# A change to a kernel

A Trainium2 kernel in raw Bass. Each change is traced through the code before it is run; then its result is given, and at the end why.

## The inputs

The reference program's inputs, by name, type and shape:

~~~text
x: float32 [4, 512, 512]
ctx_512: float32 [4, 512, 128]
L0_xattn_W0: float32 [8, 128, 64]
L0_xattn_a_self0: float32 [8, 64]
L0_xattn_a_neigh0: float32 [8, 64]
L0_xattn_b0: float32 [8, 64]
L0_xattn_W1: float32 [8, 512, 64]
L0_xattn_a_self1: float32 [8, 64]
L0_xattn_a_neigh1: float32 [8, 64]
L0_xattn_b1: float32 [8, 64]
L0_ffn_Wr: float32 [512, 1]
L0_ffn_br: float32 [1]
L0_ffn_W1: float32 [512, 2048]
L0_ffn_b1: float32 [2048]
L0_ffn_W2: float32 [2048, 512]
L0_ffn_b2: float32 [512]
L1_xattn_Wq: float32 [2048, 512]
L1_xattn_w_kc_q: float32 [16, 128, 384]
L1_xattn_w_kc_kv: float32 [16, 128, 128]
L1_xattn_W_qr: float32 [16, 384, 64]
L1_xattn_W_kr: float32 [16, 128, 64]
L1_xattn_Wo: float32 [512, 2048]
L1_ffn_SU_ug: float32 [512]
L1_ffn_SU_dp: float32 [2048]
L1_ffn_Wscale_ug: float32 [4096]
L1_ffn_Wscale_dp: float32 [512]
L1_ffn_W_up: float32 [2048, 512]
L1_ffn_W_gate: float32 [2048, 512]
L1_ffn_W_down: float32 [512, 2048]
~~~

## The kernel

This version passes the check below. Parts that the changes do not touch are left out, as marked.

~~~python
from contextlib import ExitStack
import concourse.bass as bass
from concourse import mybir
ALU = mybir.AluOpType
ACT = mybir.ActivationFunctionType
AX = mybir.AxisListType
F32 = mybir.dt.float32
P = 128
B, N, D = 4, 512, 512
NT = N // P
T = B * NT
KD = D // P
# ... lines 13 to 24 left out
def layernorm_stats(dve, act, x_res, stats, mean_var, std, rstd, sems):
    stats_done, var_done, std_done, rstd_done = sems
    def on_vector(before=lambda t: None):
        for t in range(T):
            before(t)
            dve.bn_stats(stats[:, t, :], x_res[:, t, :]).then_inc(stats_done, 1)
        dve.wait_ge(stats_done, T)
        for t in range(T):
            dve.bn_aggr(mean_var[:, t, :], stats[:, t, :]).then_inc(stats_done, 1)
        dve.wait_ge(stats_done, 2 * T)
        dve.tensor_scalar(std[:, :], mean_var[:, :, 1], LN_EPS, None, ALU.add).then_inc(var_done, 1)
        dve.wait_ge(std_done, 1)
        dve.reciprocal(rstd[:, :], std[:, :]).then_inc(rstd_done, 1)
        dve.wait_ge(rstd_done, 1)
    def on_scalar():
        act.wait_ge(var_done, 1)
        act.activation(std[:, :], std[:, :], ACT.Sqrt).then_inc(std_done, 1)
    return on_vector, on_scalar
def gat_step(nc, sem, d, x_res, ident, ident_ready, ffn_w1, ffn_loaded):
    with ExitStack() as ctx:
        sb = lambda name, shape: ctx.enter_context(nc.sbuf_tensor(name, shape, F32))
        ps = lambda name, shape: ctx.enter_context(nc.psum_tensor(name, shape, F32))
        mean_var = sb("g_mean_var", [P, T, 2])
        std, rstd = sb("g_std", [P, T]), sb("g_rstd", [P, T])
        weights = [sb("g_w0", [P, 1, GH * GO]), sb("g_w1", [P, KD, GH * GO])]
        vectors = [sb("g_v0", [P, 1, 2 * GH]), sb("g_v1", [P, KD, 2 * GH])]
        a_rows = sb("g_a_rows", [P, 4, GH * GO])
        bias = sb("g_bias", [P, 2, GH * GO])
        ctx_in = sb("g_ctx_in", [P, B, N])
        ctx_t = sb("g_ctx_t", [P, 2, N])
        hidden_t = sb("g_hidden_t", [P, 2, GP, N])
        head_out, low = sb("g_head_out", [P, 2, NT, P]), sb("g_low", [P, N])
        mask = sb("g_mask", [P, 2, NT, N])
        row_min, mask_max = sb("g_row_min", [P, NT]), sb("g_mask_max", [P, NT])
        feat = sb("g_feat", [P, 2, NT, GH * GO])
        self_neigh = sb("g_self_neigh", [P, 2, NT, 2 * GH])
        self_part = sb("g_self_part", [P, 2, NT, GH])
        neigh_row = sb("g_neigh_row", [P, 2, N])
        NA, NE = 4, 5
        base = sb("g_base", [P, NA, N])
        expo = sb("g_expo", [P, NE, N])
        neg_max, sums, rsums = sb("g_neg_max", [P, 8]), sb("g_sums", [P, 2, NT, 2]), sb("g_rsums", [P, NT, 2])
        NS = 4
        probs_t = sb("g_probs_t", [P, NS, NT, P])
        product = low
        stats = head_out[:, 0, 0, 0:T * 6].rearrange("p (t s) -> p t s", t=T)
        neigh_ps = [ps(f"g_neigh_ps{i}", [P, N]) for i in range(2)]
        relu_ps = [ps(f"g_relu_ps{i}", [P, N]) for i in range(2)]
        turn_ps = [ps(f"g_turn_ps{i}", [P, N]) for i in range(2)]
        out_ps = [ps(f"g_out_ps{i}", [P, N]) for i in range(2)]
        x_loaded, w_loaded = sem("g_x_loaded"), sem("g_w_loaded")
        ctx_loaded, ctx_ready = sem("g_ctx_loaded"), sem("g_ctx_ready")
        ln_sems = [sem("g_stats_done"), sem("g_var_done"), sem("g_std_done"), sem("g_rstd_done")]
        product_done, vectors_ready = sem("g_product_done"), sem("g_vectors_ready")
        mask_step, parts_ready = sem("g_mask_step"), sem("g_parts_ready")
        neigh_filled, row_ready, base_ready = sem("g_neigh_filled"), sem("g_row_ready"), sem("g_base_ready")
        relu_ready, expo_ready, exp_done = sem("g_relu_ready"), sem("g_expo_ready"), sem("g_exp_done")
        rsum_ready = sem("g_rsum_ready")
        turned, turn_free = sem("g_turned"), sem("g_turn_free")
        attn_done, out_free = sem("g_attn_done"), sem("g_out_free")
        low_ready, low_exp, elu_ready = sem("g_low_ready"), sem("g_low_exp"), sem("g_elu_ready")
        x_added = sem("g_x_added")
        SEGMENTS = [(0, 0), (0, 1), (1, 0), (1, 1)]
        SEG = GH * NT
        TILES = len(SEGMENTS) * SEG
        HEADS, PAIRS = TILES // NT, TILES // (2 * NT)
        MASK_STEPS = 4 * NT + 1
        LAG = NT
        DIVIDE, LOW_EXP, ELU = 13, 14, 15
        def extras(i):
            segment, step = i // SEG, i % SEG
            found = []
            if step in (16, 24) and SEGMENTS[segment][0] == 0:
                found.append(("pair", segment, (step - 16) // 8))
            if step in (0, 8) and segment and SEGMENTS[segment - 1][0] == 0:
                found.append(("pair", segment - 1, 2 + step // 8))
            if segment + 1 < len(SEGMENTS):
                if step == 13:
                    found.append(("self", segment + 1, 0))
                if step in (15, 19, 23, 27):
                    found.append(("feature", segment + 1, (step - 15) // 4))
            return found
        order = [("self", 0, 0)] + [("feature", 0, t) for t in range(NT)]
        for i in range(TILES):
            order += [("tile", i // SEG, i % SEG)] + extras(i)
        USES = len(order)
        assert USES % 2 == 0
        def use_of(*use):
            return order.index(use)
        butterflies = DownButterflies(sem, d["down_t"], d["down_turned"], a_rows, sb)
        block = ctx.enter_context(nc.Block())
# ... lines 116 to 125 stand in the diff
            butterflies.load_and_store(sp)
        @block.gpsimd
        def _(pool):
            pool.sem_inc(base_ready, 8)
            with pool.Fori(0, B // 2) as p:
                for i in range(TILES):
                    head, (layer, graph) = i // NT, SEGMENTS[i // SEG]
                    pool.wait_ge(row_ready, p * HEADS + head + 1)
                    pool.wait_ge(expo_ready, p * TILES + i + 1)
                    pool.tensor_tensor(base[:, i % NA, :], mask[:, graph, i % NT, :], neigh_row[:, head % 2, :],
                                       ALU.add).then_inc(base_ready, 1)
                    if i % (2 * NT) == 2 * NT - 1:
                        step = i // (2 * NT)
                        butterflies.step(pool, 2 * p + step // butterflies.STEPS, step % butterflies.STEPS)
        @block.tensor
        def _(pe):
            pe.sem_inc(attn_done, NS)
            pe.wait_ge(ident_ready, 16)
            pe.wait_ge(vectors_ready, 2 + 2 * KD)
            with pe.Fori(0, B // 2) as p:
                def turn(u, pieces, source_ready):
                    pe.wait_ge(turn_free, p * USES + u + 1)
                    pe.wait_ge(*source_ready)
                    for c, piece in enumerate(pieces):
                        last = pe.transpose(turn_ps[u % 2][:, c * P:(c + 1) * P], piece, ident[:, :])
                    last.then_inc(turned, 1)
                def source(segment, c, t):
                    layer, graph = SEGMENTS[segment]
                    at = slice(t * P, (t + 1) * P)
                    return ctx_t[:, graph, at] if layer == 0 else hidden_t[:, graph, c, at]
# ... lines 156 to 225 left out
        def _(act):
            act.sem_inc(relu_ready, 8)
            for i, name in enumerate(("a_self0", "a_neigh0", "a_self1", "a_neigh1")):
                act.dma_start(a_rows[:, i, :], d[name].rearrange("h o -> (h o)").partition_broadcast(P)
                              ).then_inc(w_loaded, 16)
            act.dma_start(weights[0][:, 0, :], d["W0"]).then_inc(w_loaded, 16)
            act.dma_start(weights[1][:, :, :], d["W1"]).then_inc(w_loaded, 16)
            for i, name in enumerate(("b0", "b1")):
                act.dma_start(bias[:, i, :], d[name].rearrange("h o -> (h o)").partition_broadcast(P)
                              ).then_inc(w_loaded, 16)
            layernorm_stats(None, act, x_res, stats, mean_var, std, rstd, ln_sems)[1]()
            with act.Fori(0, B // 2) as p:
                def neighbour_row(head):
                    act.wait_ge(neigh_filled, p * HEADS + head + 1)
                    act.wait_ge(base_ready, p * TILES + NT * head + NT)
                    act.activation(neigh_row[:, head % 2, :], neigh_ps[head % 2][:, :], ACT.Copy, scale=SLOPE
                                   ).then_inc(row_ready, 1)
                neighbour_row(0)
                for i in range(TILES - SEG + LOW_EXP + 3 * 8 + 1):
                    if i < TILES:
                        segment, head, t = i // SEG, i // NT, i % NT
                        if i % SEG == 0:
                            act.wait_ge(parts_ready, p * len(SEGMENTS) + segment + 1)
                        act.wait_ge(expo_ready, p * TILES + i - 2 + 1 + NA)
                        act.activation(relu_ps[i % 2][:, :], neigh_ps[head % 2][:, :], ACT.Relu,
                                       bias=self_part[:, segment % 2, t, head % GH:head % GH + 1], scale=1.0 - SLOPE
                                       ).then_inc(relu_ready, 1)
                    if 1 <= i <= TILES:
                        n = i - 1
                        act.wait_ge(expo_ready, p * TILES + n + 1 + NA)
                        act.activation(expo[:, n % NE, :], expo[:, n % NE, :], ACT.Exp,
                                       bias=neg_max[:, n % 8:n % 8 + 1], scale=-1.0,
                                       accum_out=sums[:, n // 8 % 2, n % NT, n // NT % 2:n // NT % 2 + 1]
                                       ).then_inc(exp_done, 1)
                    if i % NT == 2 and i // NT + 1 < HEADS:
                        neighbour_row(i // NT + 1)
                    if i >= LOW_EXP and (i - LOW_EXP) % 8 == 0:
                        act.wait_ge(low_ready, p * PAIRS + (i - LOW_EXP) // 8 + 1)
                        act.activation(low[:, :], low[:, :], ACT.Exp).then_inc(low_exp, 1)
        @block.vector
        def _(dve):
            dve.sem_inc(expo_ready, NA)
# ... lines 268 to 274 stand in the diff
                    for side in range(2):
                        if n_products:
                            dve.wait_ge(vectors_ready, n_products)
                        dve.tensor_tensor(product[:, :], weights[layer][:, c, :], a_rows[:, 2 * layer + side, :],
                                          ALU.mult).then_inc(product_done, 1)
                        n_products += 1
                        dve.wait_ge(product_done, n_products)
                        dve.tensor_reduce(vectors[layer][:, c, side * GH:(side + 1) * GH],
                                          product[:, :].rearrange("p (h o) -> p h o", h=GH), AX.X, ALU.add
                                          ).then_inc(vectors_ready, 1)
            layernorm_stats(dve, None, x_res, stats, mean_var, std, rstd, ln_sems)[0](
                lambda t: dve.wait_ge(x_loaded, 16 * (t // NT + 1)) if t % NT == 0 else None)
            with dve.Fori(0, B // 2) as p:
                def mask_of(graph):
                    first = p * 2 * MASK_STEPS + graph * MASK_STEPS
                    tile = lambda t: bass.ds(p * 2 * NT + graph * NT + t, 1)
                    own = mask[:, graph, :, :]
                    def normed(t):
                        dve.tensor_scalar(own[:, t, :], x_res[:, tile(t), :].rearrange("p a c -> p (a c)"),
                                          mean_var[:, tile(t), 0], rstd[:, tile(t)], ALU.subtract, ALU.mult
                                          ).then_inc(mask_step, 1)
                    def complement(t):
                        dve.wait_ge(mask_step, first + NT)
                        dve.tensor_scalar(own[:, t, :], own[:, t, :], -1.0, 1.0, ALU.mult, ALU.add
                                          ).then_inc(mask_step, 1)
                    def smallest(t):
                        dve.wait_ge(mask_step, first + 2 * NT)
                        dve.tensor_reduce(row_min[:, t:t + 1], own[:, t, :], AX.X, ALU.min).then_inc(mask_step, 1)
                    def scaled(t):
                        if t == 0:
                            dve.wait_ge(mask_step, first + 3 * NT)
                            dve.tensor_scalar(mask_max[:, :], row_min[:, :], MASK_VAL, None, ALU.mult
                                              ).then_inc(mask_step, 1)
                            dve.wait_ge(mask_step, first + 3 * NT + 1)
                        dve.tensor_scalar(own[:, t, :], own[:, t, :], MASK_VAL, mask_max[:, t:t + 1],
                                          ALU.mult, ALU.subtract).then_inc(mask_step, 1)
                    return [(step, t) for step in (normed, complement, smallest, scaled) for t in range(NT)]
                def self_copy(segment):
                    u = use_of("self", segment, 0)
                    dve.wait_ge(turned, p * USES + u + 1)
                    columns = turn_ps[u % 2][:, 0:NT * 2 * GH].rearrange("p (t h) -> p t h", t=NT)
                    dve.tensor_scalar(self_part[:, segment % 2, :, :], columns[:, :, 0:GH], 1.0 - SLOPE, None,
                                      ALU.mult).then_inc(parts_ready, 1)
                    dve.tensor_copy(self_neigh[:, segment % 2, :, :], columns).then_inc(turn_free, 1)
# ... lines 319 to 345 left out
                def elu(pair):
# ... lines 347 to 350 left out
                    if layer == 1:
                        q = pair % GP
                        x_part = x_res[:, bass.ds(p * 2 * NT + graph * NT, NT), q * P:(q + 1) * P]
# ... lines 354 to 356 left out
                dve.tensor_copy(ctx_t[:, :, :], ctx_in[:, bass.ds(2 * p, 2), :]).then_inc(ctx_ready, 1)
# ... lines 358 to 468 left out
def routed_ffn_step(nc, sem, d, x_res, ident, ffn_w1, ffn_loaded, down_mixed):
    with ExitStack() as ctx:
        sb = lambda name, shape: ctx.enter_context(nc.sbuf_tensor(name, shape, F32))
# ... lines 472 to 474 left out
        stats, mean_var = sb("r_stats", [P, T, 6]), sb("r_mean_var", [P, T, 2])
        std, rstd = sb("r_std", [P, T]), sb("r_rstd", [P, T])
        wr_row, b2_row = sb("r_wr_row", [P, D]), sb("r_b2_row", [P, D])
        br, b1 = sb("r_br", [P, 1]), sb("r_b1", [P, KH])
        before, not_before = sb("r_before", [P, NT, N]), sb("r_not_before", [P, NT, N])
# ... lines 480 to 488 left out
        expo, weight = sb("r_expo", [P, PT]), sb("r_weight", [P, T])
        total, rtotal = sb("r_total", [P, 2]), sb("r_rtotal", [P, 2])
        onehot, onehot_t = sb("r_onehot", [P, PT, P]), sb("r_onehot_t", [P, T, P])
# ... lines 492 to 501 left out
        ln_sems = [sem("r_stats_done"), sem("r_var_done"), sem("r_std_done"), sem("r_rstd_done")]
# ... lines 503 to 524 left out
        def _(pool):
            for pair in range(2):
                for i in range(PT):
                    pool.wait_ge(y_ready, pair * PT + i + 1)
                    tile = pair * PT + i
                    pool.tensor_tensor(x_res[:, tile, :], x_res[:, tile, :], y[:, i, :], ALU.add
# ... lines 531 to 534 left out
        def _(pe):
# ... lines 536 to 585 left out
            for tile in range(T):
# ... lines 587 to 592 left out
        def _(act):
            layernorm_stats(None, act, x_res, stats, mean_var, std, rstd, ln_sems)[1]()
# ... lines 595 to 610 left out
        def _(dve):
            layernorm_stats(dve, None, x_res, stats, mean_var, std, rstd, ln_sems)[0]()
            dve.wait_ge(loaded, 16 * LOADS)
            for pair in range(2):
# ... lines 615 to 617 left out
                for i in range(PT):
                    tile = pair * PT + i
                    dve.tensor_scalar(y[:, i, :], x_res[:, tile, :], mean_var[:, tile, 0:1], rstd[:, tile:tile + 1],
# ... lines 621 to 669 left out
                for g in range(2):
                    at = (2 * pair + g) * NT
                    w = dve.tensor_scalar(weight[:, at:at + NT], expo[:, g * NT:(g + 1) * NT], rtotal[:, g:g + 1],
                                          None, ALU.mult)
                w.then_inc(total_step, 1)
                dve.wait_ge(gathered, pair + 1)
                dve.tensor_copy(fx_t[:, :, pair * P:(pair + 1) * P],
                                fx_ps[:, :].rearrange("p (c r) -> p c r", c=KD)).then_inc(fx_copied, 1)
                for half in range(2):
                    dve.wait_ge(turned, 2 * pair + half + 1)
                    at = pair * PT + half * NT
                    dve.tensor_copy(onehot_t[:, at:at + NT, :], turn_ps[half][:, :].rearrange(
                        "p (t n) -> p t n", t=NT)).then_inc(turn_copied, 1)
            for r in range(2):
                dve.wait_ge(out_filled, r + 1)
                dve.tensor_tensor(picks_out[:, r, :], row_ps[r][:, :], b2_row[:, :], ALU.add).then_inc(out_ready, 1)
            dve.wait_ge(total_step, 8)
            dve.wait_ge(y_added, T)
            for tile in range(T):
                dve.wait_ge(scattered, tile + 1)
                dve.scalar_tensor_tensor(x_res[:, tile, :], turn_ps[tile % 2][:, :], weight[:, tile:tile + 1],
                                         x_res[:, tile, :], ALU.mult, ALU.add).then_inc(x_updated, 1)
def cross_attention_step(nc, sem, d, x_res, ident):
    with ExitStack() as outer:
        F32R = mybir.dt.float32r
        HIGH, LOW = 0, 1
        keep = lambda name, shape, dt=F32: outer.enter_context(nc.sbuf_tensor(name, shape, dt))
        XP = XH // 2
        q_w = keep("x_q_w", [P, KD, XH * XR])
# ... lines 699 to 704 stand in the diff
            KC = DCQ // P
            wq = sb("x_wq", [P, 2, XH, P])
# ... lines 707 to 717 stand in the diff
            o_high, o_low = sem("x_o_high_done"), sem("x_o_low_done")
            block = ctx.enter_context(nc.Block())
            AP_, QP, OP = 2, KD * 2, XH
            wo_v = d["wo"]
            LOADS = 7
            @block.sync
            def _(sp):
                sp.dma_start(kcq_t[:, :, :, :], d["kcq"]).then_inc(a_loaded, 16)
                sp.dma_start(wqr[:, :, :, :], d["wqr"]).then_inc(a_loaded, 16)
                def load_q(c):
                    sp.dma_start(wq[:, c % 2, :, :], d["wq"][:, :, c * P:(c + 1) * P]).then_inc(q_loaded[c % 2], 16)
                def load_o(n):
                    at = 4 * (n % 2)
                    sp.dma_start(wo_t[:, at:at + 4, :], wo_v[:, 4 * n:4 * n + 4, :]).then_inc(o_loaded[n % 2], 16)
                load_q(0)
                load_q(1)
                sp.wait_ge(filled, AP_)
                load_o(0)
                for c in range(2, KD):
                    sp.wait_ge(filled, AP_ + 2 * (c - 1))
                    load_q(c)
                load_o(1)
                for n in range(2, XH // 4):
                    sp.wait_ge(filled, AP_ + QP + 4 * (n - 1))
                    load_o(n)
            @block.gpsimd
            def _(pool):
                steps = 0
                def step(ins):
# ... lines 747 to 750 left out
                pool.wait_ge(ctx_loaded, 16 * LOADS)
# ... lines 752 to 756 left out
            def _(pe):
# ... lines 758 to 769 left out
                                             start=(c == 0), stop=(c == KC - 1))
                    last.then_inc(filled, 1)
                    use += 1
                pe.wait_ge(copied, AP_)
                for c in range(KD):
                    pe.wait_ge(q_loaded[c % 2], 16 * (c // 2 + 1))
                    for half in range(2):
                        out = begin()
                        for i in range(8):
                            h = half * 8 + i
                            last = pe.matmul(out[:, i * XR:(i + 1) * XR], wq[:, c % 2, h, :],
                                             latent[:, h, :], start=True, stop=True)
                        last.then_inc(filled, 1)
                        use += 1
                pe.wait_ge(ctx_loaded, 16 * LOADS)
                for h in range(XH):
                    out = begin()
                    pe.wait_ge(o_loaded[h // 4 % 2], 16 * (h // 8 + 1))
                    if h >= 4:
                        pe.wait_ge(o_low, h - 3)
                    pe.matmul(out[:, :], kckv[:, h, :], wo_t[:, h % 8, :], start=True, stop=True).then_inc(filled, 1)
                    use += 1
            @block.scalar
            def _(act):
                H = F_IN // 2
                ctx_t_v = d["ctx_t"].rearrange("b f n -> f b n")
                for dst, src in ((kv_t[:, :, :], ctx_t_v), (swapped_t[0:H, :, :], ctx_t_v[H:F_IN]),
                                 (swapped_t[H:F_IN, :, :], ctx_t_v[0:H]), (cos_t[:, :], d["cos_t"]),
                                 (sin_t[:, :], d["sin_t"]),
# ... lines 799 to 810 stand in the diff
                    dve.tensor_copy(latent[:, half * 8:(half + 1) * 8, :], mm_ps[use % 4][:, :].rearrange(
                        "p (h r) -> p h r", h=8)).then_inc(copied, 1)
                    use += 1
                for c in range(KD):
                    for half in range(2):
                        dve.wait_ge(filled, use + 1)
                        dve.tensor_copy(q_w[:, c, half * N:(half + 1) * N], mm_ps[use % 4][:, :]).then_inc(copied, 1)
                        use += 1
                for h in range(XH):
                    dve.wait_ge(o_high, h + 1)
                    dve.tensor_tensor(o_split[LOW][:, h, :], mm_ps[use % 4][:, :],
                                      o_split[HIGH][:, h, :].bitcast(F32), ALU.subtract).then_inc(o_low, 1)
                    use += 1
# ... lines 824 to 831 stand in the diff
            kv_now = sb("x_kv_now", [P, N])
            kv_split = [sb("x_kv_high", [P, NT, F_IN], F32R), sb("x_kv_low", [P, NT, F_IN], F32R)]
            kq_split = [sb("x_kq_high", [P, 2, 2, N], F32R), sb("x_kq_low", [P, 2, 2, N], F32R)]
            neg_max, sums, rsums = sb("x_neg_max", [P, 8]), sb("x_sums", [P, 8]), sb("x_rsums", [P, 8])
            probs_split = [sb("x_probs_high", [P, 2, NT, N], F32R), sb("x_probs_low", [P, 2, NT, N], F32R)]
            LS = 3
            latent_split = [sb("x_latent_high", [P, LS, N], F32R), sb("x_latent_low", [P, LS, N], F32R)]
            score_ps = [ps(f"x_score_ps{i}", [P, N]) for i in range(2)]
            turn_ps = [ps(f"x_turn_ps{i}", [P, N]) for i in range(2)]
# ... lines 841 to 847 stand in the diff
            kq_high = sem("x_kq_high")
            scored, max_ready, exp_done = sem("x_scored"), sem("x_max_ready"), sem("x_exp_done")
            rsum_ready, probs_ready = sem("x_rsum_ready"), sem("x_probs_ready")
            latent_filled, latent_high, latent_free = sem("x_latent_filled"), sem("x_latent_high"), sem("x_latent_free")
            out_filled, out_free = sem("x_out_filled"), sem("x_out_free")
            TILES = XH * NT
            PT = 2 * NT
            USES = NT + TILES
            KQ = 2 * XP
            OUTS = XP * NT
            LU = 1 + XH
            OUT_STEPS = (2, 3, 5, 6)
            LAG = 3
            STEPS = TILES + 2 * NT
            def output_at(i):
                pair, step = i // PT - 2, i % PT
                return (pair, OUT_STEPS.index(step)) if pair >= 0 and step in OUT_STEPS else None
            def keys_at(i):
                if i == 0:
                    return 1
                return (i // PT + 2) if i % PT == PT - 1 and i // PT + 2 < XP else None
            block = ctx.enter_context(nc.Block())
            @block.tensor
            def _(pe):
                def turn_y(b, t):
                    pe.wait_ge(turn_free, b * USES + t + 1)
                    pe.wait_ge(y_ready, b * NT + t + 1)
                    for c in range(KD):
                        last = pe.transpose(turn_ps[t % 2][:, c * P:(c + 1) * P], expo[:, t, c * P:(c + 1) * P],
# ... lines 877 to 895 left out
                def graph(b, final):
# ... lines 897 to 900 left out
                    for i in range(STEPS):
# ... lines 902 to 939 left out
                        if output_at(i):
                            output(b, *output_at(i))
# ... lines 942 to 962 left out
            def _(act):
# ... lines 964 to 967 left out
                def graph(b, final):
                    act.wait_ge(turned, b * USES + NT)
                    act.wait_ge(latent_filled, b * LU + 1 + 2)
                    act.activation(kv_split[HIGH][:, :, :], latent_ps[:, :].rearrange("p (k f) -> p k f", k=NT),
                                   ACT.Copy).then_inc(latent_high, 1)
                    for i in range(STEPS):
                        if i < TILES:
                            act.wait_ge(max_ready, b * TILES + i + 1)
                            act.activation(expo[:, i % NE, :], score_ps[i % 2][:, :], ACT.Exp,
                                           bias=neg_max[:, i % 8:i % 8 + 1], accum_out=sums[:, i % 8:i % 8 + 1]
                                           ).then_inc(exp_done, 1)
                        pair, step = i // PT + 1, i % PT
                        if pair < XP and step in (1, 5):
                            kq_highs(b * KQ + 2 * pair + (step == 5), pair % 2, int(step == 5))
                        n = i - LAG
                        if 0 <= n < TILES:
                            h, t = n // NT, n % NT
                            act.wait_ge(turned, b * USES + NT + n + 1)
                            if t == 0:
                                act.wait_ge(latent_filled, b * LU + h + 2)
                            act.activation(probs_split[HIGH][:, h % 2, :, t * P:(t + 1) * P],
                                           turn_ps[n % 2][:, :].rearrange("p (k n) -> p k n", k=NT), ACT.Copy
                                           ).then_inc(turn_high, 1)
                        if i >= 2 * NT and i % NT == 2:
                            h = i // NT - 2
                            act.wait_ge(out_filled, b * OUTS + (h - LS) // 2 * NT + NT + 2 * NT)
                            act.wait_ge(latent_filled, b * LU + 1 + h + 1 + 2)
                            act.activation(latent_split[HIGH][:, h % LS, :], latent_ps[:, :], ACT.Copy
                                           ).then_inc(latent_high, 1)
                    if not final:
# ... lines 998 to 1004 stand in the diff
                    graph(b, final=False)
                graph(B - 1, final=True)
            @block.vector
            def _(dve):
                def normed(b, t):
                    dve.tensor_scalar(expo[:, t, :], x_res[:, bass.ds(b * NT + t, 1), :].rearrange("p a c -> p (a c)"),
                                      mean_var[:, bass.ds(b * NT + t, 1), 0], rstd[:, bass.ds(b * NT + t, 1)],
                                      ALU.subtract, ALU.mult).then_inc(y_ready, 1)
                def y_copy(b, t):
                    dve.wait_ge(turned, b * USES + t + 1)
                    dve.tensor_copy(y_t[:, :, t * P:(t + 1) * P], turn_ps[t % 2][:, :].rearrange(
                        "p (c n) -> p c n", c=KD)).then_inc(turn_free, 1)
                def kv_copy(b):
                    dve.tensor_copy(kv_now[:, :], kv_t[:, bass.ds(b, 1), :].rearrange("p a n -> p (a n)")
                                    ).then_inc(kv_ready, 1)
                def kq_lows(count, parity, which):
                    dve.wait_ge(kq_high, count + 1)
                    dve.tensor_tensor(kq_split[LOW][:, parity, which, :], project_ps[which][:, :],
                                      kq_split[HIGH][:, parity, which, :].bitcast(F32), ALU.subtract
# ... lines 1024 to 1035 stand in the diff
                            dve.reciprocal(rsums[:, n % 8:n % 8 + 1], sums[:, n % 8:n % 8 + 1]).then_inc(rsum_ready, 1)
                            dve.wait_ge(rsum_ready, b * TILES + n + 1)
                            dve.tensor_scalar(expo[:, n % NE, :], expo[:, n % NE, :], rsums[:, n % 8:n % 8 + 1], None,
                                              ALU.mult).then_inc(probs_ready, 1)
                        if i >= 2 * NT and i % NT == 3:
                            h = i // NT - 2
                            dve.wait_ge(latent_high, b * LU + 1 + h + 1)
                            dve.tensor_tensor(latent_split[LOW][:, h % LS, :], latent_ps[:, :],
                                              latent_split[HIGH][:, h % LS, :].bitcast(F32), ALU.subtract
                                              ).then_inc(latent_free, 1)
                        if i == 1:
                            dve.wait_ge(latent_high, b * LU + 1)
                            dve.tensor_tensor(kv_split[LOW][:, :, :], latent_ps[:, :].rearrange(
                                "p (k f) -> p k f", k=NT), kv_split[HIGH][:, :, :].bitcast(F32), ALU.subtract
                                ).then_inc(latent_free, 1)
                        pair, step = i // PT + 1, i % PT
                        if pair < XP and step in (1, 5):
                            which = int(step == 5)
                            kq_lows(b * KQ + 2 * pair + which, pair % 2, which)
                        n = i - LAG - 1
                        if 0 <= n < TILES:
                            h, t = n // NT, n % NT
                            at = slice(t * P, (t + 1) * P)
                            dve.wait_ge(turn_high, b * TILES + n + 1)
                            dve.tensor_tensor(probs_split[LOW][:, h % 2, :, at],
                                              turn_ps[n % 2][:, :].rearrange("p (k n) -> p k n", k=NT),
                                              probs_split[HIGH][:, h % 2, :, at].bitcast(F32), ALU.subtract
                                              ).then_inc(turn_free, 1)
                        if not final and i == TILES - 1:
                            kv_copy(b + 1)
                        if not final and 0 <= i - TILES < NT:
                            t = i - TILES
                            dve.wait_ge(turned, b * USES + USES - NT + t + 1)
                            normed(b + 1, t)
                        if not final and 0 <= i - TILES - LAG - 1 < NT:
                            y_copy(b + 1, i - TILES - LAG - 1)
                    if not final:
                        for which in range(2):
                            kq_lows((b + 1) * KQ + which, 0, which)
                    for t in range(NT):
                        update(b, XP - 1, t)
                def update(b, pair, t):
                    dve.wait_ge(out_filled, b * OUTS + pair * NT + t + 1 + 2 * NT)
                    x_tile = x_res[:, bass.ds(b * NT + t, 1), :].rearrange("p a c -> p (a c)")
                    dve.tensor_tensor(x_tile, x_tile, out_ps[:, :], ALU.add).then_inc(out_free, 1)
                dve.sem_inc(turn_free, 2)
# ... lines 1082 to 1088 stand in the diff
                for t in range(NT):
                    y_copy(0, t)
                for which in range(2):
                    kq_lows(which, 0, which)
                with dve.Fori(0, B - 1) as b:
                    graph(b, final=False)
                graph(B - 1, final=True)
def gated_ffn_step(nc, sem, d, x_res, ident, out):
    F32R = mybir.dt.float32r
    with ExitStack() as ctx:
        sb = lambda name, shape, dt=F32: ctx.enter_context(nc.sbuf_tensor(name, shape, dt))
        ps = lambda name, shape: ctx.enter_context(nc.psum_tensor(name, shape, F32))
        stats, mean_var = sb("f_stats", [P, T, 6]), sb("f_mean_var", [P, T, 2])
        std, rstd = sb("f_std", [P, T]), sb("f_rstd", [P, T])
        hadamard, su_up = sb("f_hadamard", [P, P]), sb("f_su_up", [P, KD])
        scales = sb("f_scales", [P, 2, KF])
        scale_now = sb("f_scale_now", [P, 2, 2])
        y, y_t, half_t = sb("f_y", [P, NT, D]), sb("f_y_t", [P, KD, N]), sb("f_half_t", [P, KD, N])
        mixed = [sb("f_mixed_high", [P, B, KD, N], F32R), sb("f_mixed_low", [P, B, KD, N], F32R)]
        WCOLS = 2 * KD * P + D
        raw = sb("f_raw", [P, 2, WCOLS])
        split = [sb("f_w_high", [P, 2, WCOLS], F32R), sb("f_w_low", [P, 2, WCOLS], F32R)]
        silu, z = sb("f_silu", [P, 2, N]), sb("f_z", [P, 2, N])
        z_split = [sb("f_z_high", [P, 2, N], F32R), sb("f_z_low", [P, 2, N], F32R)]
        turn_ps = [ps(f"f_turn_ps{i}", [P, N]) for i in range(2)]
        gate_ps = [ps(f"f_gate_ps{i}", [P, N]) for i in range(2)]
        up_ps = [ps(f"f_up_ps{i}", [P, N]) for i in range(2)]
        down_ps = [ps(f"f_down_ps{i}", [P, N]) for i in range(2)]
        HIGH, LOW = 0, 1
# ... lines 1118 to 1121 left out
        ln_sems = [sem("f_stats_done"), sem("f_var_done"), sem("f_std_done"), sem("f_rstd_done")]
# ... lines 1123 to 1131 left out
        def _(sp):
# ... lines 1133 to 1150 left out
            for b in range(B):
                sp.wait_ge(down_free, ((KF - 1) * B + b + 1) * NT + 2)
                sp.dma_start(out_v[b], x_res[:, b * NT:(b + 1) * NT, :]).then_inc(stored, 16)
# ... lines 1154 to 1252 left out
        def _(act):
# ... lines 1254 to 1283 left out
            layernorm_stats(None, act, x_res, stats, mean_var, std, rstd, ln_sems)[1]()
# ... lines 1285 to 1306 left out
        def _(dve):
            dve.sem_inc(z_ready, 2)
            dve.sem_inc(down_free, 2)
            layernorm_stats(dve, None, x_res, stats, mean_var, std, rstd, ln_sems)[0]()
# ... lines 1311 to 1313 left out
            def normed(b):
                if b:
                    dve.wait_ge(turned, b * KD)
                for t in range(NT):
                    tile = b * NT + t
                    dve.tensor_scalar(y[:, t, :], x_res[:, tile, :], mean_var[:, tile, 0:1], rstd[:, tile:tile + 1],
# ... lines 1320 to 1347 left out
            def update(g, b):
                s = g * B + b
                for t in range(NT):
                    dve.wait_ge(down_filled, s * NT + t + 1 + 2 * NT)
                    dve.tensor_tensor(x_res[:, b * NT + t, :], x_res[:, b * NT + t, :], down_ps[t % 2][:, :],
                                      ALU.add).then_inc(down_free, 1)
# ... lines 1354 to 1358 left out
            for b in range(B):
# ... lines 1360 to 1366 left out
                if b:
                    update(0, b - 1)
            def chunk(g, i):
                hidden(g, i, 0)
                update(g - 1, B - 1)
                for b in range(1, B):
                    hidden(g, i, b)
                    update(g, b - 1)
# ... lines 1375 to 1378 left out
            update(KF - 1, B - 1)
def build(nc, a, out):
    with ExitStack() as ctx:
        sem = lambda name: ctx.enter_context(nc.semaphore(name))
        x_res = ctx.enter_context(nc.sbuf_tensor("x_res", [P, T, D], F32))
# ... lines 1384 to 1387 left out
        with ExitStack() as ffn:
# ... lines 1389 to 1394 left out
            gat_step(nc, sem, dict(x=a["x"], ctx_t=a["ctx_t"], W0=a["gat_w0"], W1=a["gat_w1"],
# ... lines 1396 to 1399 left out
                     x_res, ident, ident_ready, ffn_w1, ffn_loaded)
            routed_ffn_step(nc, sem, dict(Wr=a["L0_ffn_Wr"], br=a["L0_ffn_br"], b1=a["ffn_b1"], b2=a["L0_ffn_b2"],
# ... lines 1402 to 1404 left out
                            x_res, ident, ffn_w1, ffn_loaded, down_mixed)
        cross_attention_step(nc, sem, dict(wq=a["wq"], kcq=a["kcq"], wqr=a["wqr"],
                                           wo=a["wo"], kckv=a["kckv"], wkr=a["wkr"],
                                           ctx_t=a["ctx_t"],
                                           cos_t=a["cos_t"], sin_t=a["sin_t"]), x_res, ident)
        gated_ffn_step(nc, sem, dict(up_gate=a["up_gate"], down=down_mixed, hadamard=a["hadamard"],
                                     su_up=a["su_up"], up_scale=a["up_scale"], gate_scale=a["gate_scale"]),
                       x_res, ident, out)
def laid_out(i):
    import numpy as np
    def columns(v):
        return v.reshape(-1, P).T
# ... lines 1417 to 1424 left out
    return {**{n: i[n] for n in names}, "ctx_t": swap("ctx_512", 0, 2, 1),
# ... lines 1426 to 1435 left out
def constants():
    import numpy as np
    f32 = np.float32
    row, column = np.arange(N).reshape(NT, P).T[:, :, None], np.arange(N)[None, None, :]
# ... lines 1440 to 1450 left out
    return {"cos_t": np.ascontiguousarray(cos.T), "sin_t": np.ascontiguousarray(sin.T), "hadamard": hadamard,
            "ident": np.eye(P, dtype=f32), "ones": np.ones((P, P), f32), "slots": slots,
            "before": (column < row).astype(f32), "not_before": (column >= row).astype(f32)}
def kernel(**inputs):
# ... lines 1455 to 1459 left out
    arrays.update(constants())
# ... lines 1461 to 1465 left out
~~~

## The check

Each version is built for the chip and then run in the instruction-level simulator with its race detector on. The run must end, and the outputs must be finite and agree with the reference within bounds. A version can fail by a data race, a semaphore race, a deadlock, NaN or inf, wrong values, a read of memory that it has not written, or a refusal by the build. The simulator fills memory that was never written with NaN and refuses most reads of bytes that still belong to an earlier tile.

## Change 1, to the kernel above

~~~diff
--- before.py
+++ after.py
@@ -116,10 +116,12 @@
         @block.sync
         def _(sp):
             for b in range(B):
+                if b == 1:
+                    sp.wait_ge(w_loaded, 16 * 8)
                 sp.dma_start(x_res[:, b * NT:(b + 1) * NT, :],
                              d["x"][b].rearrange("(t p) c -> p t c", p=P)).then_inc(x_loaded, 16)
-                sp.dma_start(ctx_in[:, b, :], d["ctx_t"][b]).then_inc(ctx_loaded, 16)
-            sp.wait_ge(w_loaded, 16 * 8)
+                if b == 0:
+                    sp.dma_start(ctx_in[:, :, :], d["ctx_t"].rearrange("b f n -> f b n")).then_inc(ctx_loaded, 16)
             sp.dma_start(ffn_w1[:, :, :], d["ffn_w1"]).then_inc(ffn_loaded, 16)
             sp.sem_inc(butterflies.stored, 16)
             sp.wait_ge(vectors_ready, 2 + 2 * KD)
@@ -268,7 +270,7 @@
             dve.sem_inc(turn_free, 2)
             dve.sem_inc(out_free, 2)
             dve.wait_ge(w_loaded, 16 * 8)
-            dve.wait_ge(ctx_loaded, 16 * B)
+            dve.wait_ge(ctx_loaded, 16)
             n_products = 0
             for layer in range(2):
                 for c in range([1, KD][layer]):
@@ -699,6 +701,7 @@
         o_split = [keep("x_o_high", [P, XH, D], F32R), keep("x_o_low", [P, XH, D], F32R)]
         kr_w = keep("x_kr_w", [P, XH * XR])
         kv_t = keep("x_kv_t", [P, B, N])
+        mean_var, rstd = keep("x_mean_var", [P, T, 2]), keep("x_rstd", [P, T])
         with ExitStack() as ctx:
             sb = lambda name, shape: ctx.enter_context(nc.sbuf_tensor(name, shape, F32))
             ps = lambda name, shape: ctx.enter_context(nc.psum_tensor(name, shape, F32))
@@ -707,11 +710,13 @@
             kcq_t = sb("x_kcq_t", [P, KC, XH, P])
             wqr, latent = sb("x_wqr", [P, KC, XH, XR]), sb("x_latent", [P, XH, XR])
             kckv = sb("x_kckv", [P, XH, P])
+            stats, std = sb("x_stats", [P, T, 6]), sb("x_std", [P, T])
             wo_t = kcq_t[:, :, :, :].rearrange("p c h k -> p (c h k)")[:, 0:8 * D].rearrange("p (h o) -> p h o", h=8)
             swapped_t = sb("x_swapped_t", [P, B, N])
             cos_t, sin_t = sb("x_cos_t", [P, N]), sb("x_sin_t", [P, N])
             mm_ps = [ps(f"x_mm_ps{i}", [P, N]) for i in range(4)]
             ctx_loaded, rope_step = sem("x_ctx_loaded"), sem("x_rope_step")
+            ln_sems = [sem("x_stats_done"), sem("x_var_done"), sem("x_std_done"), sem("x_rstd_done")]
             a_loaded, q_loaded = sem("x_a_loaded"), [sem(f"x_q_loaded{i}") for i in range(2)]
             o_loaded = [sem(f"x_o_loaded{i}") for i in range(2)]
             filled, copied = sem("x_filled"), sem("x_copied")
@@ -799,12 +804,14 @@
                                  (kr_w[:, :].rearrange("p (h r) -> p h r", h=XH), d["wkr"]),
                                  (kckv[:, :, :], d["kckv"])):
                     act.dma_start(dst, src).then_inc(ctx_loaded, 16)
+                layernorm_stats(None, act, x_res, stats, mean_var, std, rstd, ln_sems)[1]()
                 for h in range(XH):
                     use = AP_ + QP + h
                     act.wait_ge(filled, use + 1)
                     act.activation(o_split[HIGH][:, h, :], mm_ps[use % 4][:, :], ACT.Copy).then_inc(o_high, 1)
             @block.vector
             def _(dve):
+                layernorm_stats(dve, None, x_res, stats, mean_var, std, rstd, ln_sems)[0]()
                 use = 0
                 for half in range(AP_):
                     dve.wait_ge(filled, use + 1)
@@ -824,8 +831,6 @@
         with ExitStack() as ctx:
             sb = lambda name, shape, dt=F32: ctx.enter_context(nc.sbuf_tensor(name, shape, dt))
             ps = lambda name, shape: ctx.enter_context(nc.psum_tensor(name, shape, F32))
-            stats, mean_var = sb("x_stats", [P, T, 6]), sb("x_mean_var", [P, T, 2])
-            std, rstd = sb("x_std", [P, T]), sb("x_rstd", [P, T])
             NE = 4
             expo = sb("x_expo", [P, NE, N])
             y_t = sb("x_y_t", [P, KD, N])
@@ -841,7 +846,6 @@
             latent_ps, out_ps = ps("x_latent_ps", [P, N]), ps("x_out_ps", [P, D])
             project_ps = [ps(f"x_project_ps{i}", [P, N]) for i in range(2)]
             PRODUCTS = ((HIGH, LOW), (LOW, HIGH), (HIGH, HIGH))
-            ln_sems = [sem("x_stats_done"), sem("x_var_done"), sem("x_std_done"), sem("x_rstd_done")]
             y_ready, kv_ready = sem("x_y_ready"), sem("x_kv_ready")
             turned, turn_high, turn_free = sem("x_turned"), sem("x_turn_high"), sem("x_turn_free")
             projected, project_free = sem("x_projected"), sem("x_project_free")
@@ -998,7 +1002,6 @@
                         for which in range(2):
                             kq_highs((b + 1) * KQ + which, 0, which)
                 act.sem_inc(exp_done, 2)
-                layernorm_stats(None, act, x_res, stats, mean_var, std, rstd, ln_sems)[1]()
                 for which in range(2):
                     kq_highs(which, 0, which)
                 with act.Fori(0, B - 1) as b:
@@ -1024,12 +1027,12 @@
                                       ).then_inc(project_free, 1)
                 def graph(b, final):
                     for i in range(STEPS):
+                        if i and output_at(i - 1):
+                            update(b, *output_at(i - 1))
                         if i < TILES:
                             dve.wait_ge(scored, b * TILES + i + 1)
                             dve.tensor_reduce(neg_max[:, i % 8:i % 8 + 1], score_ps[i % 2][:, :], AX.X, ALU.max,
                                               negate=True).then_inc(max_ready, 1)
-                        if i and output_at(i - 1):
-                            update(b, *output_at(i - 1))
                         if 1 <= i <= TILES:
                             n = i - 1
                             dve.wait_ge(exp_done, b * TILES + n + 1 + 2)
@@ -1082,7 +1085,6 @@
                 dve.sem_inc(project_free, 2)
                 dve.sem_inc(latent_free, 1)
                 dve.sem_inc(out_free, 1)
-                layernorm_stats(dve, None, x_res, stats, mean_var, std, rstd, ln_sems)[0]()
                 kv_copy(0)
                 for t in range(NT):
                     normed(0, t)
~~~

### Trace

1. The hunks in order.
   - `sp`, first block: the `w_loaded` wait moves ahead of the b=1 load, and four `ctx_in` loads become one.
   - `dve`: the `ctx_loaded` threshold becomes 16.
   - Cross attention, outer scope: `x_mean_var` and `x_rstd` move there.
   - First inner scope: gains `x_stats`, `x_std` and `ln_sems`.
   - First block: ACT and DVE gain the two layernorm halves.
   - Second scope: loses the four tensors, `ln_sems` and both layernorm calls.
   - `graph` on DVE: `update` moves ahead of the `scored` wait and the reduce.

2. Can the earlier `sp.wait_ge(w_loaded, 16 * 8)` stall? ACT issues 4 + 1 + 1 + 2 = 8 loads on `w_loaded` before any wait of its own, giving 128. At b=0 `sp` has already issued x[0] and `ctx_in`, so DVE's `wait_ge(ctx_loaded, 16)` needs nothing behind the new wait. x[1] to x[3] follow, and DVE asks `x_loaded` for 16, 32, 48, 64 only later. `ffn_w1` is still issued after the 128.

3. Is the single load well formed and fully awaited? The destination is `[P, B, N]`, and the source rearranged to `f b n` is the form that cross attention loads into `kv_t`, also `[P, B, N]`. Partitions stand in dim 0. One DMA adds 16. The Trainium skill's DMA page states that only the full 16 means all data has landed, and the threshold is that full count. The printed reader, `tensor_copy(ctx_t, ctx_in[:, bass.ds(2 * p, 2), :])`, follows on the same DVE stream. No other `ctx_loaded` wait of this step is printed.

4. Space. The first cross scope grows by 128 + 64 + 384 + 64 = 640 bytes per partition; its total depends on `KC`, and so on an unprinted `DCQ`. The second scope loses stats and std, 448 bytes, while mean_var and rstd only change owner. The growth is small. Each name is declared once, and no PSUM tensor is added.

5. Does the moved layernorm read finished data? `x_res` is last written by DVE's `scalar_tensor_tensor` in the routed step, in a separate block. The printed part of the new block does not write `x_res`: `sp` and ACT load weights, context and tables, and DVE writes `latent`, `q_w` and `o_split`. Order then rests on the block boundary, the boundary on which `q_w` and `o_split` also cross to later engines. `gated_ffn_step` likewise starts its statistics directly after cross attention's final `update`, so the boundary has to order precisely this kind of access.

6. Can the first block lock up? DVE runs 16 `bn_stats` (`stats_done` 16), 16 `bn_aggr` (32), then the add (`var_done` 1). ACT's loads are issued without waits; it then takes `var_done`, performs Sqrt and gives `std_done` 1. DVE takes it, writes `rstd` and waits `rstd_done` 1. Only afterwards does DVE serve `filled`. PE merely waits longer on `copied`; ACT's first `filled` wait needs uses beyond `AP_ + QP`, all reachable once DVE continues. No link leads from layernorm back to PE.

7. Who writes what `normed(0, t)` reads in the second block? `mean_var` and `rstd` under the outer names, written by DVE and waited on in the first block. The outer scope keeps their bytes alive while stats and std are released. `expo` is written before its turn by PE, as its `y_ready` wait shows.

8. Does the reordered `update` close a cycle? Previously reduce(i) preceded update(i-1); now reduce(i), and so exp(i) and everything ACT does in step i, stands behind output(i-1).
   - First trip: i = 19, output at 18 (pair 0, t 0). Its latents are heads 0 and 1. Head 1 is split at ACT step 14 and DVE step 15, both earlier.
   - Middle: output 19 uses the single `out_ps`, freed by update(18) at DVE step 19, now earlier than reduce(19). Update(19) at step 20 needs output 19, which needs no reduce(20).
   - Step 22: ACT waits for the pair's fourth output at PE step 22. That needs update(21), at DVE step 22, whose output stands in PE step 21. Nothing there calls for exp(22).
   - Last: output 70 and update at 71 lie past `TILES` = 64, where no reduce exists (with XH = 16, as the 2 × 8 head loops give).

9. Could PE's unprinted score lookahead need exp(i) before output(i-1)? Two `score_ps` banks make score(j) wait for exp(j-2), so only score(i+2), issued by PE step i-1, would need it. Lines 902 to 939 are left out; the printed lines show no such lookahead. The data of `update` (`out_ps`, one `x_res` tile) is disjoint from reduce's `score_ps` and `neg_max`, so values are unaffected.

10. Weighing: no certain fault appears. The riskiest new access is the moved `update` before the reduce; `if output_at(i): output(...)` inside PE's own step i, with its latents already split, closes it. A deadlock through the hidden PE lines remains the main residue. The forecast is a pass.

Verdict before the run: it passes the check (chance of passing: 88 in 100).

### Result

The version failed with a semaphore race.

~~~text
SemaphoreRace: DVE (I-4329) waits for semaphore $102 g_x_loaded >= 32, which can be met by SP (I-71) (incremented it to 32) and also by SP (I-73) (incremented it to 64): on hardware the wait may pass after either.
~~~

## Trying a fix

DVE's `wait_ge(x_loaded, 16 * (t // NT + 1))` asks for 32 at t = 4. The message says that SP's I-71, reaching 32, or I-73, reaching 64, may meet it. By the totals these are x[1] and x[3]. All four x loads add 16 to one semaphore, and x[1] to x[3] are in flight together across engines, so a count of 32 does not identify finished loads. Before, `wait_ge(ctx_loaded, 16 * B)` covered four `ctx_in` loads issued behind the x loads; the change to 16 removed that cover. Step 2 checks only reachability. A repair must count every x increment before the first `bn_stats`. One full wait needs no new semaphores, whereas one per load would add three that `build` holds to the end. The other printed load waits touched here count full totals.

~~~diff
--- before.py
+++ after.py
@@ -286,5 +286,5 @@
                                           ).then_inc(vectors_ready, 1)
             layernorm_stats(dve, None, x_res, stats, mean_var, std, rstd, ln_sems)[0](
-                lambda t: dve.wait_ge(x_loaded, 16 * (t // NT + 1)) if t % NT == 0 else None)
+                lambda t: dve.wait_ge(x_loaded, 16 * B) if t == 0 else None)
             with dve.Fori(0, B // 2) as p:
                 def mask_of(graph):
~~~

The only remaining printed `x_loaded` wait asks for 64, the sum of all four loads, so no uncounted increment is left to meet it. SP issues x[1] to x[3] after 128 on `w_loaded`, which ACT's eight loads supply without DVE, so no cycle arises. Weight products still precede the x wait. The remaining risk is a second fault in the moved layernorm or the reordered `update`, hidden until now; the printed counts make a pass more likely. Chance of passing: 86 in 100.

The patched version passed the check.

The run confirms that one full wait on `x_loaded` clears the report; the patched version was not run on a chip. It cures the fault but adds more order than needed: statistics of x[0] no longer overlap the later x loads. "A repair must count every x increment" is too strong, since a semaphore per load would do. The moved layernorm and `update` passed with it, untested alone.

## Why change 1 failed

The rule that decides the case comes from the Trainium skill's DMA page: with two DMAs in flight on one semaphore, early engine completions of the later one can fill the count. On hardware the result can be wrong: `bn_stats` may read an unfinished part of `x_res` (not run). Before the change, each `ctx_in` load followed its x load over the same engines, and strongly ordered increments made the full `ctx_loaded` count imply every x load.

The trace in hindsight. Step 2 left the gap: "x[1] to x[3] follow, and DVE asks `x_loaded` for 16, 32, 48, 64 only later." That shows that the counts are reached, but the step never asked whether 32 or 48 names particular transfers. Step 3 cited the full-16 rule, but applied it only to the single `ctx_in` load, which follows only x[0].

Listing the increments in the new loop shows it: three adds to `x_loaded` follow the `w_loaded` wait, and no other DVE wait covers them before the statistics.

Step 10 then ranked the moved `update` as the riskiest access and a hidden-line deadlock as the main residue. Neither was reported, and the patched version passed with that move in place. The byte counts 640 and 448, and the outputs at 18 and 70, recount correctly.

To carry over. When loads on one queue are merged or reordered, or a wait threshold drops, list which other loads' completions the old wait also guaranteed. Then recheck every partial-count wait on a semaphore shared by several DMAs in flight.
